# A change to a kernel

A Trainium2 kernel in raw Bass for eight cores. Each change is traced through the code before it is run; then its result is given, and at the end why.

## The inputs

From the reference program:

~~~python
kernel_name = 'mk_rec_standalone_d1_rec_r8_da559a'
_drawn_inputs = setup_inputs
def setup_inputs(seed: int=0):
    np.random.seed(seed)
    _w = jnp.asarray
    def _rec_inputs():
        import jax
        import jax.numpy as jnp
        _rk = jax.random.key(seed)
        r_target_item = -9.80646e-05 + 1.00041 * jax.random.normal(jax.random.fold_in(_rk, 1), (2048, 128), jnp.float32)
        r_history_sequence = -9.97791e-05 + 0.999858 * jax.random.normal(jax.random.fold_in(_rk, 2), (2048, 200, 128), jnp.float32)
        r_mask = jax.random.randint(jax.random.fold_in(_rk, 3), (2048, 200), 0, 2, jnp.int32)
        return (r_target_item, r_history_sequence, r_mask)
    r_target_item, r_history_sequence, r_mask = _rec_inputs()
    def _L0_rec_setup():
        import jax, jax.numpy as jnp
        import numpy as np
        NUM_HEADS = 4
        HEAD_DIM = 32
        SCALE = HEAD_DIM ** 0.5
        key = jax.random.key(seed)
        ks = jax.random.split(key, 7)
        B, L, D = (512, 200, 128)
        return {'target_item': jax.random.normal(ks[0], (B, D), dtype=jnp.float32), 'history_sequence': jax.random.normal(ks[1], (B, L, D), dtype=jnp.float32), 'mask': jax.random.randint(ks[2], (B, L), 0, 2, dtype=jnp.int32), 'W_q': jax.random.normal(ks[3], (D, D), dtype=jnp.float32) * 0.05, 'W_k': jax.random.normal(ks[4], (D, D), dtype=jnp.float32) * 0.05, 'W_v': jax.random.normal(ks[5], (D, D), dtype=jnp.float32) * 0.05, 'W_o': jax.random.normal(ks[6], (D, D), dtype=jnp.float32) * 0.05}
    _L0_rec_all = _L0_rec_setup()
    _L0_rec_in = {k: v for k, v in _L0_rec_all.items() if k in ('W_q', 'W_k', 'W_v', 'W_o')}
    del _L0_rec_all
    return {'r_target_item': r_target_item, 'r_history_sequence': r_history_sequence, 'r_mask': r_mask, 'L0_rec_W_q': _L0_rec_in['W_q'], 'L0_rec_W_k': _L0_rec_in['W_k'], 'L0_rec_W_v': _L0_rec_in['W_v'], 'L0_rec_W_o': _L0_rec_in['W_o']}
def setup_inputs(seed=0):
    import zlib
    import numpy as np
    out = dict(_drawn_inputs(seed))
    spreads = {}
    factors = {}
    for name, (base, spread) in spreads.items():
        noise = np.random.default_rng([zlib.crc32(name.encode()), seed]).standard_normal(out[name].shape)
        drawn = base * np.exp(spread * noise) if base else spread * noise
        out[name] = jnp.asarray(drawn.astype(out[name].dtype))
    for name, factor in factors.items():
        out[name] = (out[name] * factor).astype(out[name].dtype)
    return out
~~~

## The kernel

This version passes the check below. Parts that the changes do not touch are left out, as marked.

~~~python
from contextlib import ExitStack
import concourse.bass as bass
from concourse import mybir
P = 128
TILES = 4
A = 4
PAIR = 2
J = 16
QUAD = P // A
GROUP = TILES * A * PAIR
LOADS = [(0, 4), (4, 8), (8, 11), (11, 13)]
FINE_LOADS = [(0, 2), (2, 4), (4, 6), (6, 8), (8, 10), (10, 12), (12, 13)]
NEG = -3.0e38
FLOOR = -1.0e37
def target_attention(nc, consts, hist, hist_end, mask, yT):
    F32 = mybir.dt.float32
    BF16 = mybir.dt.bfloat16
    I32 = mybir.dt.int32
    ALU = mybir.AluOpType
    ACT = mybir.ActivationFunctionType
    AX = mybir.AxisListType
    D, B = yT.shape
    L = mask.shape[1]
    FULL = L // J
    T = FULL + 1
    END = L - FULL * J
    HD = QUAD
    H = D // HD
    NB = D // HD
    M = A * H * PAIR
    HB = H * PAIR
    S = T * QUAD
    GROUPS = B // GROUP
    CG = P // GROUP
    CHUNKS = B // P
    XBUFS = 4
    SCALE = HD ** 0.5
    STEP = P * TILES * D
    assert END * 2 == J and M == QUAD and GROUPS % XBUFS == 0
    WHOLE = GROUPS - 1
    UNITS = [(g, 0, T) for g in range(WHOLE)] + [(GROUPS - 1, 0, 8), (GROUPS - 1, 8, T)]
    A1, B1 = WHOLE, WHOLE + 1
    FINE = GROUPS - 2
    TURNED = [LOADS if g < FINE else FINE_LOADS for g in range(GROUPS)]
    def loads(g):
        return LOADS if g < FINE else FINE_LOADS
    WARM_UPS = 4
    NU = len(UNITS)
    PARTS = [[u for u in range(NU) if UNITS[u][0] == g] for g in range(GROUPS)]
    JOINED = [g for g in range(GROUPS) if len(PARTS[g]) > 1]
    def steps(u):
        return UNITS[u][1:]
    def last_of(u):
        g = UNITS[u][0]
        return g if u == PARTS[g][-1] else None
    def turned_until(g, t):
        return sum(len(TURNED[i]) for i in range(g)) + sum(t0 < t for t0, _ in TURNED[g])
    COPIES = [(tile, a) for tile in range(TILES) for a in range(A)]
    def act_copies(u):
        return {A1: COPIES[0:4], B1: COPIES[0:6]}.get(u, COPIES[0:8])
    def dve_copies(u):
        return {A1: COPIES[4:9], B1: COPIES[6:10]}.get(u, [])
    def pool_copies(u):
        return {A1: COPIES[9:16], B1: COPIES[10:16]}.get(u, COPIES[8:16])
    ctx = ExitStack()
    with ctx:
        def sb(name, shape, dt=F32):
            return ctx.enter_context(nc.sbuf_tensor(name, shape, dt))
        def bank(name):
            return ctx.enter_context(nc.psum_tensor(name, [P, 512], F32))
        def sem(name):
            return ctx.enter_context(nc.semaphore(name))
# ... lines 73 to 78 left out
        negmax = sb("negmax", [P, NU])
        total = sb("total", [P, NU])
        inverse = sb("inverse", [P, GROUPS])
        group_negmax = sb("group_negmax", [P, GROUPS])
        rescale = sb("rescale", [P, NU])
        rescaled = sb("rescaled", [P, NU])
        group_total = sb("group_total", [P, GROUPS])
        factor = sb("factor", [P, NU])
        ctx_part = [sb(f"ctx_part{n}", [P, D]) for n in range(len(JOINED))]
        ctx_rows = [sb(f"ctx_rows{k}", [P, D]) for k in range(2)]
        ctxT = sb("ctxT", [P, GROUPS, TILES * A, H, PAIR])
        y_out = sb("y_out", [P, B])
        mask_in = sb("mask_in", [P, CHUNKS, L], I32)
        masked = [sb(f"masked{c}", [P, T, PAIR, J], BF16) for c in range(CHUNKS)]
        picks = sb("picks", [P, CG * TILES, A, H, PAIR], BF16)
# ... lines 94 to 97 left out
        outW = sb("outW", [P, H, D])
# ... lines 99 to 103 left out
        ps_scores = [bank(f"ps_scores{k}") for k in range(2)]
        ps_ctx = [bank(f"ps_ctx{k}") for k in range(4)]
        ps_trans = bank("ps_trans")
        ps_y = bank("ps_y")
# ... lines 108 to 132 left out
        uT_ready = sem("uT_ready")
# ... lines 134 to 137 left out
        negmax_ready = sem("negmax_ready")
        exp_ready = sem("exp_ready")
        probsT_ready = sem("probsT_ready")
# ... lines 141 to 143 left out
        weights_by_dve = sem("weights_by_dve")
        ctx_ready = sem("ctx_ready")
        joint_step = sem("joint_step")
        group_negmax_ready = sem("group_negmax_ready")
        rescale_ready = sem("rescale_ready")
        factor_ready = sem("factor_ready")
        part_scaled = sem("part_scaled")
        ctx_by_act = sem("ctx_by_act")
        ctx_by_dve = sem("ctx_by_dve")
        ctxT_ready = sem("ctxT_ready")
        ctxT_copied = sem("ctxT_copied")
        y_ready = sem("y_ready")
        y_copied = sem("y_copied")
        y_stored = sem("y_stored")
        def make_masked(engine, c):
            for b2 in range(PAIR):
                engine.tensor_scalar(masked[c][:, 0:FULL, b2, :],
                                     mask_in[:, c, 0:FULL * J].rearrange("p (t j) -> p t j", j=J), 0.0,
                                     wrong_half[:, b2:b2 + 1], ALU.is_equal, ALU.max)
                last = engine.tensor_scalar(masked[c][:, FULL, b2, 0:J:2], mask_in[:, c, FULL * J:L], 0.0,
                                            wrong_half[:, b2:b2 + 1], ALU.is_equal, ALU.max)
            return last
        def ctx_bank(u):
            return ps_ctx[u % 4][:, 0:D]
        def score_columns(u):
            t0, t1 = steps(u)
            return slice(S - (t1 - t0) * QUAD, S)
        def trans_columns(g):
            return ps_scores[A1 % 2][:, 0:P] if g == GROUPS - 1 else ps_trans[:, 0:P]
        def wait_ctx_rows(engine, g):
            if g in JOINED:
                engine.wait_ge(ctx_by_dve, JOINED.index(g) + 1)
            else:
                engine.wait_ge(ctx_by_act, g + 1)
        PROJECTED = [(0, 3), (3, GROUPS)]
        STORED_EARLY = PROJECTED[-1][0] * GROUP
        block = ctx.enter_context(nc.Block())
        @block.sync
        def _(sp):
            def load(g, i):
                k, (t0, t1) = g % XBUFS, loads(g)[i]
                whole = min(t1, FULL)
                loaded = x_loaded[k][i] if g < FINE else fine_loaded[g - FINE][i]
                if whole > t0:
                    rows = hist[g][t0 * STEP:whole * STEP].rearrange("(p f) -> p f", p=P)
                    sp.dma_start(x[k][:, t0:whole].rearrange("p t s d -> p (t s d)"), rows).then_inc(loaded, 16)
                if t1 == T:
                    if g < XBUFS:
                        sp.wait_ge(x_end_zeroed, k + 1)
                    sp.dma_start(x[k][0:P:2, FULL], hist_end[g]).then_inc(loaded, 16)
            sp.dma_start(packed, consts).then_inc(consts_loaded, 16)
            load(0, 0)
            sp.dma_start(mask_in[:], mask.rearrange("(c p) l -> p c l", p=P)).then_inc(mask_loaded, 16)
            for i in range(1, len(loads(0))):
                load(0, i)
            for g in range(1, GROUPS):
                if g == XBUFS - 1:
                    sp.wait_ge(scores_ready, 1)
                    sp.wait_ge(outW_ready, 1)
                    sp.wait_ge(keys_ready, CG + 1)
                if g >= XBUFS:
                    sp.wait_ge(ctx_ready, PARTS[g - XBUFS][-1] + 1)
                for i in range(len(loads(g))):
                    load(g, i)
            sp.wait_ge(y_copied, len(PROJECTED) - 1)
            sp.dma_start(yT[:, 0:STORED_EARLY], y_out[:, 0:STORED_EARLY]).then_inc(y_stored, 16)
            sp.wait_ge(y_copied, len(PROJECTED))
            sp.dma_start(yT[:, STORED_EARLY:B], y_out[:, STORED_EARLY:B]).then_inc(y_stored, 16)
            sp.wait_ge(y_stored, 32)
        @block.gpsimd
        def _(pool):
            nc.gpsimd.memset(ident[:], 0.0).then_inc(ident_zeroed, 1)
            pool.wait_ge(ident_zeroed, 1)
            nc.gpsimd.affine_select(out=ident[:], in_=ident[:], compare_op=ALU.not_equal, fill=1.0, base=0,
                                    pattern=[[-1, P]], channel_multiplier=1).then_inc(ident_ready, 1)
            nc.gpsimd.memset(picks[:], 0.0).then_inc(picks_zeroed, 1)
            nc.gpsimd.memset(x[0][:, FULL], 0.0).then_inc(x_end_zeroed, 1)
            for c in range(CHUNKS):
                nc.gpsimd.memset(masked[c][:], 1.0).then_inc(masked_set, 1)
            pool.wait_ge(picks_zeroed, 1)
            for b2 in range(PAIR):
                view = picks[:, :, :, :, b2]
                nc.gpsimd.affine_select(out=view, in_=view, compare_op=ALU.not_equal, fill=NEG, base=-b2,
                                        pattern=[[-A * PAIR, CG * TILES], [-PAIR, A], [0, H]],
                                        channel_multiplier=1).then_inc(picks_ready, 1)
            for k in range(1, XBUFS):
                nc.gpsimd.memset(x[k][:, FULL], 0.0).then_inc(x_end_zeroed, 1)
            nc.gpsimd.memset(weights[1][:], 0.0).then_inc(weights_zeroed, 1)
            for c in range(1, CHUNKS):
                nc.gpsimd.memset(keys[c][:], 0.0).then_inc(keys_zeroed, 1)
            pool.wait_ge(mask_loaded, 16)
            pool.wait_ge(masked_set, CHUNKS)
            pool.wait_ge(wrong_half_ready, PAIR)
            make_masked(nc.gpsimd, 1).then_inc(masked_ready[1], 1)
            pool.wait_ge(weights_zeroed, 2)
            pool.wait_ge(masked_ready[1], 1)
            for u in range(NU):
                pool.wait_ge(probsT_ready, u + 1)
                if u >= 2:
                    pool.wait_ge(ctx_ready, u - 1)
                t0, t1 = steps(u)
                for tile, a in pool_copies(u):
                    last = nc.gpsimd.tensor_copy(weights[u % 2][QUAD * a:QUAD * (a + 1), t0:t1, tile, a, :],
                                                 probsT[u % 2][QUAD * tile:QUAD * (tile + 1), t0:t1, a, :])
                last.then_inc(weights_by_pool, 1)
        @block.vector
        def _(dve):
            def transpose_rows(g, t0, t1):
                k = g % XBUFS
                load = sum(end <= t0 for _, end in loads(g))
                if g >= FINE:
                    dve.wait_ge(fine_loaded[g - FINE][load], 16)
                else:
                    dve.wait_ge(x_loaded[k][load], (g // XBUFS + 1) * (32 if t1 == T else 16))
                if t0 == 0 and g >= 2:
                    dve.wait_ge(scores_ready, PARTS[g - 2][-1] + 1)
                nc.vector.transpose(xT[g % 2][:, t0:t1].rearrange("p t s b j -> p (t s b j)"),
                                    x[k][:, t0:t1].rearrange("p t s d -> p (t s d)")).then_inc(xT_ready, 1)
            def take_max(u):
                dve.wait_ge(scores_ready, u + 1)
                nc.vector.reduce_max(negmax[:, u:u + 1], ps_scores[u % 2][:, score_columns(u).start:S + 1], AX.X,
                                     negate=True).then_inc(negmax_ready, 1)
            def transpose_probs(u):
                t0, t1 = steps(u)
                dve.wait_ge(exp_ready, u + 1)
                if u >= 2:
                    dve.wait_ge(weights_by_act, u - 1)
                    dve.wait_ge(weights_by_pool, u - 1)
                nc.vector.transpose(probsT[u % 2][:, t0:t1].rearrange("p t a m -> p (t a m)"),
                                    probs[u % 2][:, t0:t1].rearrange("p t j -> p (t j)")).then_inc(probsT_ready, 1)
                g = last_of(u)
                if g is not None and g not in JOINED:
                    nc.vector.reciprocal(inverse[:, g:g + 1], total[:, u:u + 1]).then_inc(inverse_ready, 1)
            def copy_weights(u):
                t0, t1 = steps(u)
                dve.wait_ge(probsT_ready, u + 1)
                dve.wait_ge(ctx_ready, u - 1)
                for tile, a in dve_copies(u):
                    last = nc.vector.tensor_copy(weights[u % 2][QUAD * a:QUAD * (a + 1), t0:t1, tile, a, :],
                                                 probsT[u % 2][QUAD * tile:QUAD * (tile + 1), t0:t1, a, :])
                last.then_inc(weights_by_dve, 1)
            def joint_max(g):
                parts = slice(PARTS[g][0], PARTS[g][-1] + 1)
                dve.wait_ge(negmax_ready, PARTS[g][-1] + 1)
                nc.vector.tensor_reduce(group_negmax[:, g:g + 1], negmax[:, parts], AX.X,
                                        ALU.min).then_inc(group_negmax_ready, 1)
            def joint_factors(g, step):
                n = JOINED.index(g)
                parts = slice(PARTS[g][0], PARTS[g][-1] + 1)
                u0, u1 = PARTS[g]
                if step == 0:
                    dve.wait_ge(rescale_ready, n + 1)
                    dve.wait_ge(exp_ready, u0 + 1)
                    nc.vector.tensor_tensor(rescaled[:, u0:u0 + 1], rescale[:, u0:u0 + 1], total[:, u0:u0 + 1],
                                            ALU.mult).then_inc(joint_step, 1)
                if step == 1:
                    dve.wait_ge(joint_step, 3 * n + 1)
                    dve.wait_ge(exp_ready, u1 + 1)
                    nc.vector.scalar_tensor_tensor(group_total[:, g:g + 1], rescale[:, u1:u1 + 1], total[:, u1:u1 + 1],
                                                   rescaled[:, u0:u0 + 1], ALU.mult, ALU.add).then_inc(joint_step, 1)
                if step == 2:
                    dve.wait_ge(joint_step, 3 * n + 2)
                    nc.vector.reciprocal(inverse[:, g:g + 1], group_total[:, g:g + 1]).then_inc(joint_step, 1)
                if step == 3:
                    dve.wait_ge(joint_step, 3 * n + 3)
                    nc.vector.tensor_scalar(factor[:, parts], rescale[:, parts], inverse[:, g:g + 1], None,
                                            ALU.mult).then_inc(factor_ready, 1)
            def join_parts(g):
                n = JOINED.index(g)
                acc = ctx_part[n]
                done = sum(len(PARTS[i]) - 1 for i in JOINED[:n])
                dve.wait_ge(part_scaled, done + 1)
                if g >= 2:
                    dve.wait_ge(ctxT_ready, g - 1)
                for u in PARTS[g][1:]:
                    dve.wait_ge(ctx_ready, u + 1)
                    last = u == PARTS[g][-1]
                    if u != PARTS[g][1]:
                        dve.wait_ge(part_scaled, done + u - PARTS[g][0])
                    op = nc.vector.scalar_tensor_tensor(ctx_rows[g % 2][:] if last else acc[:], ctx_bank(u),
                                                        factor[:, u:u + 1], acc[:], ALU.mult, ALU.add)
                    op.then_inc(ctx_by_dve if last else part_scaled, 1)
            def transpose_u(c):
                dve.wait_ge(u_ready, c + 1)
                nc.vector.transpose(uT[c], ps_u[c][:]).then_inc(uT_ready, 1)
            def set_floor(k):
                nc.vector.memset(ps_scores[k][:, S:S + 1], FLOOR).then_inc(floor_set, 1)
            nc.vector.memset(zeros[:], 0.0).then_inc(zeros_ready, 1)
            nc.vector.memset(keys[0][:], 0.0).then_inc(keys_zeroed, 1)
            nc.vector.memset(weights[0][:], 0.0).then_inc(weights_zeroed, 1)
            set_floor(0)
            dve.wait_ge(ident_ready, 1)
            for b2 in range(PAIR):
                nc.vector.reduce_sum(wrong_half[:, b2:b2 + 1], ident[:, 1 - b2:P:PAIR],
                                     AX.X).then_inc(wrong_half_ready, 1)
            first, second, *rest = TURNED[0]
            transpose_rows(0, *first)
# ... lines 341 to 358 left out
            G2, G1 = GROUPS - 2, GROUPS - 1
            for t0, t1 in TURNED[G2]:
                transpose_rows(G2, t0, t1)
                if t1 == 4:
                    take_max(G2 - 1)
                if t1 == 8:
                    transpose_probs(G2 - 1)
            first, second, *rest, fifth = TURNED[G1]
            transpose_rows(G1, *first)
            take_max(G2)
            transpose_rows(G1, *second)
            transpose_probs(G2)
            for t0, t1 in rest[:-1]:
                transpose_rows(G1, t0, t1)
            take_max(A1)
            transpose_rows(G1, *rest[-1])
            transpose_probs(A1)
            transpose_rows(G1, *fifth)
            take_max(B1)
            joint_max(G1)
            copy_weights(A1)
            joint_factors(G1, 0)
            transpose_probs(B1)
            copy_weights(B1)
            joint_factors(G1, 1)
            joint_factors(G1, 2)
            joint_factors(G1, 3)
            join_parts(G1)
        @block.scalar
        def _(act):
            def exponential(u):
                t0, t1 = steps(u)
                act.wait_ge(negmax_ready, u + 1)
                if u >= 2:
                    act.wait_ge(probsT_ready, u - 1)
                nc.scalar.activation(probs[u % 2][:, t0:t1].rearrange("p t j -> p (t j)"),
                                     ps_scores[u % 2][:, score_columns(u)], ACT.Exp, bias=negmax[:, u:u + 1],
                                     accum_out=total[:, u:u + 1]).then_inc(exp_ready, 1)
            def copy_weights(u, first=0, end=None):
                copies = act_copies(u)
                end = len(copies) if end is None else end
                if first == 0:
                    act.wait_ge(probsT_ready, u + 1)
                    if u < 2:
                        act.wait_ge(weights_zeroed, 2)
                    else:
                        act.wait_ge(ctx_ready, u - 1)
                t0, t1 = steps(u)
                for tile, a in copies[first:end]:
                    last = nc.scalar.copy(weights[u % 2][QUAD * a:QUAD * (a + 1), t0:t1, tile, a, :],
                                          probsT[u % 2][QUAD * tile:QUAD * (tile + 1), t0:t1, a, :])
                if end == len(copies):
                    last.then_inc(weights_by_act, 1)
            def rescale_parts(g):
                parts = slice(PARTS[g][0], PARTS[g][-1] + 1)
                act.wait_ge(group_negmax_ready, JOINED.index(g) + 1)
                nc.scalar.activation(rescale[:, parts], negmax[:, parts], ACT.Exp, bias=group_negmax[:, g:g + 1],
                                     scale=-1.0).then_inc(rescale_ready, 1)
            def scale_first_part(g):
                u, n = PARTS[g][0], JOINED.index(g)
                act.wait_ge(ctx_ready, u + 1)
                act.wait_ge(factor_ready, n + 1)
                nc.scalar.activation(ctx_part[n][:], ctx_bank(u), ACT.Copy,
                                     scale=factor[:, u:u + 1]).then_inc(part_scaled, 1)
            def normalize_ctx(g):
                u = PARTS[g][0]
                act.wait_ge(ctx_ready, u + 1)
                act.wait_ge(inverse_ready, g + 1)
                if g >= 2:
                    act.wait_ge(ctxT_ready, g - 1)
                nc.scalar.activation(ctx_rows[g % 2][:], ctx_bank(u), ACT.Copy,
                                     scale=inverse[:, g:g + 1]).then_inc(ctx_by_act, 1)
            def copy_ctxT(g):
                act.wait_ge(ctxT_ready, g + 1)
                nc.scalar.copy(ctxT[:, g].rearrange("p n h b -> p (n h b)"), trans_columns(g)).then_inc(ctxT_copied, 1)
            def copy_y(n):
                cols = slice(GROUP * PROJECTED[n][0], GROUP * PROJECTED[n][1])
                act.wait_ge(y_ready, n + 1)
                nc.scalar.copy(y_out[:, cols], ps_y[:, cols]).then_inc(y_copied, 1)
            def copy_targetT(c):
                act.wait_ge(tgtT_ready, 1)
                nc.scalar.copy(tgtT[c][:], ps_trans[:, P * c:P * (c + 1)].rearrange(
                    "p (n a b) -> p a n b", a=A, b=PAIR)).then_inc(tgtT_copied, 1)
            def place_keys(c, groups):
                rows_of = range(groups[0] * TILES, (groups[-1] + 1) * TILES)
# ... lines 444 to 463 left out
            for h in range(H):
                last = nc.scalar.copy(outW[:, h, :], ps_product[h][:, 0:D])
            last.then_inc(outW_ready, 1)
            for gc in range(1, CG):
                place_keys(0, [gc])
            act.wait_ge(uT_ready, 2)
            place_keys(1, range(CG))
            for u in range(WHOLE - 1):
# ... lines 472 to 474 left out
                copy_weights(u)
                if u >= 1:
                    normalize_ctx(u - 1)
            copy_y(0)
            copy_ctxT(WHOLE - 3)
            exponential(WHOLE - 1)
            copy_weights(WHOLE - 1)
            normalize_ctx(WHOLE - 2)
            copy_ctxT(WHOLE - 2)
            exponential(A1)
            copy_weights(A1, 0, 2)
            exponential(B1)
            rescale_parts(GROUPS - 1)
            copy_weights(A1, 2)
            copy_weights(B1)
            normalize_ctx(WHOLE - 1)
            scale_first_part(GROUPS - 1)
            copy_ctxT(WHOLE - 1)
            copy_ctxT(GROUPS - 1)
            copy_y(1)
        @block.tensor
        def _(pe):
            def landing(n):
                pe.br(f"onward_{n}")
                nc.switch_body(f"landing_{n}", valid_engines=[mybir.EngineType.PE])
                pe.wait_ge(ident_ready, 1)
                pe.br(f"returned_{n}")
                nc.switch_body(f"onward_{n}", valid_engines=[mybir.EngineType.PE])
            def visit(n):
                pe.br(f"landing_{n}")
                nc.switch_body(f"returned_{n}", valid_engines=[mybir.EngineType.PE])
# ... lines 506 to 508 left out
            def mask_scores(u):
                g = UNITS[u][0]
                c, gc = g // CG, g % CG
                t0, t1 = steps(u)
                if t0 == 0 and g <= CG:
                    pe.wait_ge(keys_ready, g + 1)
                if t0 == 0 and gc == 0:
                    pe.wait_ge(masked_ready[c], 1)
                if u < 2:
                    pe.wait_ge(floor_set, u + 1)
                if u >= 2:
                    pe.wait_ge(exp_ready, u - 1)
                nc.tensor.matmul(ps_scores[u % 2][:, score_columns(u)],
                                 picks[:, gc * TILES:(gc + 1) * TILES].rearrange("p n a h b -> p (n a h b)"),
                                 masked[c][:, t0:t1].rearrange("p t b j -> p (t b j)"),
                                 start=True, stop=False)
            def scores(u, s0, s1):
                g = UNITS[u][0]
                c, gc = g // CG, g % CG
                t0, t1 = steps(u)
                cols = score_columns(u)
                span = slice(cols.start + (s0 - t0) * QUAD, cols.start + (s1 - t0) * QUAD)
                pe.wait_ge(xT_ready, turned_until(g, s1))
                for b in range(NB):
                    for tile in range(TILES):
                        last = nc.tensor.matmul(ps_scores[u % 2][QUAD * tile:QUAD * (tile + 1), span],
                                                keys[c][:, b, gc * TILES + tile].rearrange("p a h i -> p (a h i)"),
                                                xT[g % 2][:, s0:s1, tile, b, :], start=False,
                                                stop=(s1 == t1 and b == NB - 1), tile_position=(0, QUAD * tile))
                if s1 == t1:
                    last.then_inc(scores_ready, 1)
            def weighted(u, s0, s1):
                g = UNITS[u][0]
                t0, t1 = steps(u)
                if u == 0:
                    pe.wait_ge(outW_ready, 1)
                if s0 == t0:
                    pe.wait_ge(weights_by_act, u + 1)
                    pe.wait_ge(weights_by_pool, u + 1)
                    if dve_copies(u):
                        pe.wait_ge(weights_by_dve, u - A1 + 1)
                for t in range(s0, s1):
                    for tile in range(TILES):
                        op = nc.tensor.matmul(ctx_bank(u)[QUAD * tile:QUAD * (tile + 1), :],
                                              weights[u % 2][:, t, tile].rearrange("p a m -> p (a m)"),
                                              x[g % XBUFS][:, t, tile, :],
                                              start=(t == t0), stop=(t == t1 - 1), tile_position=(0, QUAD * tile))
                if s1 == t1:
                    op.then_inc(ctx_ready, 1)
            def transpose_ctx(g):
                wait_ctx_rows(pe, g)
                if g == GROUPS - 1:
                    pe.wait_ge(exp_ready, A1 + 1)
                elif g >= 1:
                    pe.wait_ge(ctxT_copied, g)
                nc.tensor.transpose(trans_columns(g), ctx_rows[g % 2][:], ident[:]).then_inc(ctxT_ready, 1)
            def project(n):
                g0, g1 = PROJECTED[n]
                pe.wait_ge(ctxT_copied, g1)
                if n == 0:
                    pe.wait_ge(uT_ready, 1)
                else:
                    pe.wait_ge(y_copied, n)
                for h in range(H):
                    last = nc.tensor.matmul(ps_y[:, GROUP * g0:GROUP * g1], outW[:, h, :], ctxT[:, g0:g1, :, h, :],
                                            start=(h == 0), stop=(h == H - 1))
                last.then_inc(y_ready, 1)
            visit(2)
            pe.wait_ge(ident_ready, 1)
            pe.wait_ge(consts_loaded, 16)
            for c in range(CHUNKS):
                last = nc.tensor.transpose(ps_trans[:, P * c:P * (c + 1)], tgt[:, c, :], ident[:])
            last.then_inc(tgtT_ready, 1)
            for h in range(H):
                rows = slice(HD * h, HD * (h + 1))
                nc.tensor.matmul(ps_product[h][:, 0:D], wq[rows, :], wk[rows, :], start=True, stop=True,
                                 tile_position=(HD * h, 0)).then_inc(score_product_ready, 1)
            pe.wait_ge(scoreW_ready, 1)
            for c in range(CHUNKS):
                pe.wait_ge(tgtT_copied, c + 1)
                nc.tensor.matmul(ps_u[c][:], tgtT[c][:].rearrange("p a n b -> p (a n b)"), scoreW,
                                 start=True, stop=True).then_inc(u_ready, 1)
            nc.tensor.transpose(ps_trans[:, 2 * P:3 * P], wo, ident[:]).then_inc(woT_ready, 1)
            pe.wait_ge(zeros_ready, 1)
            pe.wait_ge(uT_ready, 1)
            keep_busy(WARM_UPS, ps_y[:, 0:256])
            pe.wait_ge(woT_copied, 1)
            for h in range(H):
                rows = slice(HD * h, HD * (h + 1))
                last = nc.tensor.matmul(ps_product[h][:, 0:D], wv[rows, :], woT[rows, :], start=True, stop=True,
                                        tile_position=(HD * h, 0))
            last.then_inc(out_product_ready, 1)
            pe.wait_ge(picks_ready, PAIR)
            visit(3)
            for u in range(WHOLE - 1):
                if u == WHOLE - 2:
                    project(0)
                mask_scores(u)
                scores(u, 0, T)
                visit(4 + u)
# ... lines 609 to 612 left out
                if u >= 1:
                    weighted(u - 1, 0, 7)
                    if u < WHOLE - 2:
                        pe.wait_ge(xT_ready, turned_until(u + 1, 8))
                    weighted(u - 1, 7, T)
            landing(WHOLE - 1)
            mask_scores(WHOLE - 1)
            scores(WHOLE - 1, 0, 8)
            mask_scores(A1)
            scores(WHOLE - 1, 8, 12)
            scores(WHOLE - 1, 12, T)
            transpose_ctx(WHOLE - 3)
            weighted(WHOLE - 2, 0, 8)
            landing(7)
            weighted(WHOLE - 2, 8, T)
            scores(A1, 0, 4)
            mask_scores(B1)
            scores(A1, 4, 8)
            transpose_ctx(WHOLE - 2)
            weighted(WHOLE - 1, 0, 2)
            landing(8)
            scores(B1, 8, 10)
            weighted(WHOLE - 1, 2, 5)
            scores(B1, 10, 12)
            weighted(WHOLE - 1, 5, 6)
            landing(9)
            scores(B1, 12, T)
            weighted(WHOLE - 1, 6, T)
            weighted(A1, 0, 8)
            weighted(B1, 8, T)
            transpose_ctx(WHOLE - 1)
            transpose_ctx(GROUPS - 1)
            project(1)
NCORES = 8
def kernel(r_target_item, r_history_sequence, r_mask, L0_rec_W_q, L0_rec_W_k, L0_rec_W_v, L0_rec_W_o):
    import numpy as np
    from concourse.bass_utils import run_bass_kernel_spmd
    target, history, mask = (np.asarray(a) for a in (r_target_item, r_history_sequence, r_mask))
    b, l, d = history.shape
    rows = b // NCORES
# ... lines 653 to 660 left out
    end = np.ascontiguousarray(h[..., full:, :].transpose(0, 1, 3, 4, 2, 5)).reshape(
        NCORES, rows // GROUP, A * PAIR * (l - full), TILES, d)
    maps = []
    for i in range(NCORES):
        part = slice(i * rows, (i + 1) * rows)
        consts = np.concatenate([L0_rec_W_q, L0_rec_W_k, L0_rec_W_v, L0_rec_W_o, *target[part].reshape(-1, P, d)], axis=1)
        maps.append({"consts": np.ascontiguousarray(consts), "hist": main[i], "hist_end": end[i],
                     "mask": np.ascontiguousarray(mask[part])})
    nc = bass.Bass("TRN2", target_bir_lowering=False)
    args = [nc.dram_tensor(name, a.shape, mybir.dt.from_np(a.dtype), kind="ExternalInput").ap()
            for name, a in maps[0].items()]
    yT = nc.dram_tensor("yT", (d, rows), mybir.dt.float32, kind="ExternalOutput").ap()
    target_attention(nc, *args, yT)
    results = run_bass_kernel_spmd(nc, maps, core_ids=list(range(NCORES))).results
    return np.concatenate([np.ascontiguousarray(results[i]["yT"].T) for i in range(NCORES)], axis=0)
~~~

## The check

Each version is built for the chip and then run in the instruction-level simulator with its race detector on. The run must end, and the outputs must be finite and agree with the reference within bounds. A version can fail by a data race, a semaphore race, a deadlock, NaN or inf, wrong values, a read of memory that it has not written, or a refusal by the build. The simulator fills memory that was never written with NaN and refuses most reads of bytes that still belong to an earlier tile. The race detector takes semaphore waits and drains, with what follows from them, as order. Queue order serves between TensorE's matmuls and transposes, except in the row-tile case below; on another engine it does not order a compute instruction's write after an earlier compute instruction's read, whatever the distance. It also counts as data races, when nothing orders them, two engines on one PSUM bank and 32-partition quadrant, reads included; two matmuls from different row tiles of one tiling mode into one bank and quadrant; and two Pool instructions in which different Q7 cores both read or both write the same 16 partitions, the cores being counted from each operand's start partition. A wait on an engine's compute instruction covers its earlier compute instructions. Most reads of SBUF or PSUM bytes last written under another tensor's name are refused, padding included.

## Change 1, to the kernel above

~~~diff
--- before.py
+++ after.py
@@ -10,17 +10,18 @@
 GROUP = TILES * A * PAIR
 LOADS = [(0, 4), (4, 8), (8, 11), (11, 13)]
 FINE_LOADS = [(0, 2), (2, 4), (4, 6), (6, 8), (8, 10), (10, 12), (12, 13)]
+PROJECTED = 3
 NEG = -3.0e38
 FLOOR = -1.0e37
-def target_attention(nc, consts, hist, hist_end, mask, yT):
+def target_attention(nc, consts, hist, hist_end, mask, yT, y_rows):
     F32 = mybir.dt.float32
     BF16 = mybir.dt.bfloat16
     I32 = mybir.dt.int32
     ALU = mybir.AluOpType
     ACT = mybir.ActivationFunctionType
     AX = mybir.AxisListType
-    D, B = yT.shape
-    L = mask.shape[1]
+    D = yT.shape[0]
+    B, L = mask.shape
     FULL = L // J
     T = FULL + 1
     END = L - FULL * J
@@ -44,6 +45,8 @@
     TURNED = [LOADS if g < FINE else FINE_LOADS for g in range(GROUPS)]
     def loads(g):
         return LOADS if g < FINE else FINE_LOADS
+    BY_ROWS = [(PROJECTED, 6), (6, GROUPS)]
+    TURNED_COLUMNS = PROJECTED * GROUP
     WARM_UPS = 4
     NU = len(UNITS)
     PARTS = [[u for u in range(NU) if UNITS[u][0] == g] for g in range(GROUPS)]
@@ -57,11 +60,11 @@
         return sum(len(TURNED[i]) for i in range(g)) + sum(t0 < t for t0, _ in TURNED[g])
     COPIES = [(tile, a) for tile in range(TILES) for a in range(A)]
     def act_copies(u):
-        return {A1: COPIES[0:4], B1: COPIES[0:6]}.get(u, COPIES[0:8])
+        return {A1: COPIES[0:5], B1: COPIES[0:6]}.get(u, COPIES[0:8])
     def dve_copies(u):
-        return {A1: COPIES[4:9], B1: COPIES[6:10]}.get(u, [])
+        return {A1: COPIES[5:10], B1: COPIES[6:10]}.get(u, [])
     def pool_copies(u):
-        return {A1: COPIES[9:16], B1: COPIES[10:16]}.get(u, COPIES[8:16])
+        return {A1: COPIES[10:16], B1: COPIES[10:16]}.get(u, COPIES[8:16])
     ctx = ExitStack()
     with ctx:
         def sb(name, shape, dt=F32):
@@ -79,15 +82,14 @@
         negmax = sb("negmax", [P, NU])
         total = sb("total", [P, NU])
         inverse = sb("inverse", [P, GROUPS])
-        group_negmax = sb("group_negmax", [P, GROUPS])
         rescale = sb("rescale", [P, NU])
-        rescaled = sb("rescaled", [P, NU])
         group_total = sb("group_total", [P, GROUPS])
         factor = sb("factor", [P, NU])
         ctx_part = [sb(f"ctx_part{n}", [P, D]) for n in range(len(JOINED))]
         ctx_rows = [sb(f"ctx_rows{k}", [P, D]) for k in range(2)]
-        ctxT = sb("ctxT", [P, GROUPS, TILES * A, H, PAIR])
-        y_out = sb("y_out", [P, B])
+        ctxT = sb("ctxT", [P, H, GROUPS, TILES * A, PAIR])
+        y_out = sb("y_out", [P, TURNED_COLUMNS])
+        y_part = [sb(f"y_part{n}", [(g1 - g0) * GROUP, D]) for n, (g0, g1) in enumerate(BY_ROWS)]
         mask_in = sb("mask_in", [P, CHUNKS, L], I32)
         masked = [sb(f"masked{c}", [P, T, PAIR, J], BF16) for c in range(CHUNKS)]
         picks = sb("picks", [P, CG * TILES, A, H, PAIR], BF16)
@@ -144,7 +146,7 @@
         weights_by_dve = sem("weights_by_dve")
         ctx_ready = sem("ctx_ready")
         joint_step = sem("joint_step")
-        group_negmax_ready = sem("group_negmax_ready")
+        running_max_set = sem("running_max_set")
         rescale_ready = sem("rescale_ready")
         factor_ready = sem("factor_ready")
         part_scaled = sem("part_scaled")
@@ -154,6 +156,8 @@
         ctxT_copied = sem("ctxT_copied")
         y_ready = sem("y_ready")
         y_copied = sem("y_copied")
+        part_ready = [sem(f"part_ready{n}") for n in range(len(BY_ROWS))]
+        part_copied = [sem(f"part_copied{n}") for n in range(len(BY_ROWS))]
         y_stored = sem("y_stored")
         def make_masked(engine, c):
             for b2 in range(PAIR):
@@ -163,6 +167,9 @@
                 last = engine.tensor_scalar(masked[c][:, FULL, b2, 0:J:2], mask_in[:, c, FULL * J:L], 0.0,
                                             wrong_half[:, b2:b2 + 1], ALU.is_equal, ALU.max)
             return last
+        def part_bank(n):
+            g0, g1 = BY_ROWS[n]
+            return [ps_y, ps_ctx[(WHOLE - 2) % 4]][n][0:(g1 - g0) * GROUP, D * (1 - n) * 2:D * (1 - n) * 2 + D]
         def ctx_bank(u):
             return ps_ctx[u % 4][:, 0:D]
         def score_columns(u):
@@ -175,8 +182,6 @@
                 engine.wait_ge(ctx_by_dve, JOINED.index(g) + 1)
             else:
                 engine.wait_ge(ctx_by_act, g + 1)
-        PROJECTED = [(0, 3), (3, GROUPS)]
-        STORED_EARLY = PROJECTED[-1][0] * GROUP
         block = ctx.enter_context(nc.Block())
         @block.sync
         def _(sp):
@@ -205,11 +210,13 @@
                     sp.wait_ge(ctx_ready, PARTS[g - XBUFS][-1] + 1)
                 for i in range(len(loads(g))):
                     load(g, i)
-            sp.wait_ge(y_copied, len(PROJECTED) - 1)
-            sp.dma_start(yT[:, 0:STORED_EARLY], y_out[:, 0:STORED_EARLY]).then_inc(y_stored, 16)
-            sp.wait_ge(y_copied, len(PROJECTED))
-            sp.dma_start(yT[:, STORED_EARLY:B], y_out[:, STORED_EARLY:B]).then_inc(y_stored, 16)
-            sp.wait_ge(y_stored, 32)
+            sp.wait_ge(y_copied, 1)
+            sp.dma_start(yT, y_out[:]).then_inc(y_stored, 16)
+            for n, (g0, g1) in enumerate(BY_ROWS):
+                rows = slice((g0 - PROJECTED) * GROUP, (g1 - PROJECTED) * GROUP)
+                sp.wait_ge(part_copied[n], 1)
+                sp.dma_start(y_rows[rows], y_part[n][:]).then_inc(y_stored, 16)
+            sp.wait_ge(y_stored, 16 * (1 + len(BY_ROWS)))
         @block.gpsimd
         def _(pool):
             nc.gpsimd.memset(ident[:], 0.0).then_inc(ident_zeroed, 1)
@@ -261,6 +268,8 @@
                                     x[k][:, t0:t1].rearrange("p t s d -> p (t s d)")).then_inc(xT_ready, 1)
             def take_max(u):
                 dve.wait_ge(scores_ready, u + 1)
+                if u == B1:
+                    dve.wait_ge(running_max_set, 1)
                 nc.vector.reduce_max(negmax[:, u:u + 1], ps_scores[u % 2][:, score_columns(u).start:S + 1], AX.X,
                                      negate=True).then_inc(negmax_ready, 1)
             def transpose_probs(u):
@@ -274,55 +283,50 @@
                 g = last_of(u)
                 if g is not None and g not in JOINED:
                     nc.vector.reciprocal(inverse[:, g:g + 1], total[:, u:u + 1]).then_inc(inverse_ready, 1)
-            def copy_weights(u):
-                t0, t1 = steps(u)
-                dve.wait_ge(probsT_ready, u + 1)
-                dve.wait_ge(ctx_ready, u - 1)
-                for tile, a in dve_copies(u):
+            def copy_weights(u, first=0, end=None):
+                copies = dve_copies(u)
+                end = len(copies) if end is None else end
+                t0, t1 = steps(u)
+                if first == 0:
+                    dve.wait_ge(probsT_ready, u + 1)
+                    dve.wait_ge(ctx_ready, u - 1)
+                for tile, a in copies[first:end]:
                     last = nc.vector.tensor_copy(weights[u % 2][QUAD * a:QUAD * (a + 1), t0:t1, tile, a, :],
                                                  probsT[u % 2][QUAD * tile:QUAD * (tile + 1), t0:t1, a, :])
-                last.then_inc(weights_by_dve, 1)
-            def joint_max(g):
-                parts = slice(PARTS[g][0], PARTS[g][-1] + 1)
-                dve.wait_ge(negmax_ready, PARTS[g][-1] + 1)
-                nc.vector.tensor_reduce(group_negmax[:, g:g + 1], negmax[:, parts], AX.X,
-                                        ALU.min).then_inc(group_negmax_ready, 1)
+                if end == len(copies):
+                    last.then_inc(weights_by_dve, 1)
+            def hand_on_max(u):
+                dve.wait_ge(negmax_ready, u + 1)
+                nc.vector.tensor_scalar(ps_scores[(u + 1) % 2][:, S:S + 1], negmax[:, u:u + 1], -1.0, None,
+                                        ALU.mult).then_inc(running_max_set, 1)
             def joint_factors(g, step):
                 n = JOINED.index(g)
-                parts = slice(PARTS[g][0], PARTS[g][-1] + 1)
                 u0, u1 = PARTS[g]
                 if step == 0:
                     dve.wait_ge(rescale_ready, n + 1)
-                    dve.wait_ge(exp_ready, u0 + 1)
-                    nc.vector.tensor_tensor(rescaled[:, u0:u0 + 1], rescale[:, u0:u0 + 1], total[:, u0:u0 + 1],
-                                            ALU.mult).then_inc(joint_step, 1)
+                    dve.wait_ge(exp_ready, u1 + 1)
+                    nc.vector.scalar_tensor_tensor(group_total[:, g:g + 1], rescale[:, u0:u0 + 1], total[:, u0:u0 + 1],
+                                                   total[:, u1:u1 + 1], ALU.mult, ALU.add).then_inc(joint_step, 1)
                 if step == 1:
-                    dve.wait_ge(joint_step, 3 * n + 1)
-                    dve.wait_ge(exp_ready, u1 + 1)
-                    nc.vector.scalar_tensor_tensor(group_total[:, g:g + 1], rescale[:, u1:u1 + 1], total[:, u1:u1 + 1],
-                                                   rescaled[:, u0:u0 + 1], ALU.mult, ALU.add).then_inc(joint_step, 1)
+                    dve.wait_ge(joint_step, 2 * n + 1)
+                    nc.vector.reciprocal(inverse[:, g:g + 1], group_total[:, g:g + 1]).then_inc(joint_step, 1)
                 if step == 2:
-                    dve.wait_ge(joint_step, 3 * n + 2)
-                    nc.vector.reciprocal(inverse[:, g:g + 1], group_total[:, g:g + 1]).then_inc(joint_step, 1)
-                if step == 3:
-                    dve.wait_ge(joint_step, 3 * n + 3)
-                    nc.vector.tensor_scalar(factor[:, parts], rescale[:, parts], inverse[:, g:g + 1], None,
+                    dve.wait_ge(joint_step, 2 * n + 2)
+                    nc.vector.tensor_scalar(factor[:, u0:u0 + 1], rescale[:, u0:u0 + 1], inverse[:, g:g + 1], None,
                                             ALU.mult).then_inc(factor_ready, 1)
             def join_parts(g):
                 n = JOINED.index(g)
-                acc = ctx_part[n]
-                done = sum(len(PARTS[i]) - 1 for i in JOINED[:n])
-                dve.wait_ge(part_scaled, done + 1)
+                u1 = PARTS[g][1]
+                dve.wait_ge(part_scaled, n + 1)
+                dve.wait_ge(joint_step, 2 * n + 2)
                 if g >= 2:
                     dve.wait_ge(ctxT_ready, g - 1)
-                for u in PARTS[g][1:]:
-                    dve.wait_ge(ctx_ready, u + 1)
-                    last = u == PARTS[g][-1]
-                    if u != PARTS[g][1]:
-                        dve.wait_ge(part_scaled, done + u - PARTS[g][0])
-                    op = nc.vector.scalar_tensor_tensor(ctx_rows[g % 2][:] if last else acc[:], ctx_bank(u),
-                                                        factor[:, u:u + 1], acc[:], ALU.mult, ALU.add)
-                    op.then_inc(ctx_by_dve if last else part_scaled, 1)
+                dve.wait_ge(ctx_ready, u1 + 1)
+                nc.vector.scalar_tensor_tensor(ctx_rows[g % 2][:], ctx_bank(u1), inverse[:, g:g + 1],
+                                               ctx_part[n][:], ALU.mult, ALU.add).then_inc(ctx_by_dve, 1)
+            def copy_part(n):
+                dve.wait_ge(part_ready[n], 1)
+                nc.vector.tensor_copy(y_part[n][:], part_bank(n)).then_inc(part_copied[n], 1)
             def transpose_u(c):
                 dve.wait_ge(u_ready, c + 1)
                 nc.vector.transpose(uT[c], ps_u[c][:]).then_inc(uT_ready, 1)
@@ -359,31 +363,31 @@
             G2, G1 = GROUPS - 2, GROUPS - 1
             for t0, t1 in TURNED[G2]:
                 transpose_rows(G2, t0, t1)
-                if t1 == 4:
+                if t1 == 6:
                     take_max(G2 - 1)
                 if t1 == 8:
                     transpose_probs(G2 - 1)
-            first, second, *rest, fifth = TURNED[G1]
+            take_max(G2)
+            first, *rest, sixth, seventh = TURNED[G1]
             transpose_rows(G1, *first)
-            take_max(G2)
-            transpose_rows(G1, *second)
             transpose_probs(G2)
-            for t0, t1 in rest[:-1]:
+            for t0, t1 in rest:
                 transpose_rows(G1, t0, t1)
             take_max(A1)
-            transpose_rows(G1, *rest[-1])
+            hand_on_max(A1)
+            transpose_rows(G1, *sixth)
             transpose_probs(A1)
-            transpose_rows(G1, *fifth)
+            transpose_rows(G1, *seventh)
+            copy_weights(A1, 0, 2)
             take_max(B1)
-            joint_max(G1)
-            copy_weights(A1)
-            joint_factors(G1, 0)
+            copy_weights(A1, 2)
             transpose_probs(B1)
             copy_weights(B1)
+            joint_factors(G1, 0)
             joint_factors(G1, 1)
             joint_factors(G1, 2)
-            joint_factors(G1, 3)
             join_parts(G1)
+            copy_part(0)
         @block.scalar
         def _(act):
             def exponential(u):
@@ -409,10 +413,10 @@
                                           probsT[u % 2][QUAD * tile:QUAD * (tile + 1), t0:t1, a, :])
                 if end == len(copies):
                     last.then_inc(weights_by_act, 1)
-            def rescale_parts(g):
-                parts = slice(PARTS[g][0], PARTS[g][-1] + 1)
-                act.wait_ge(group_negmax_ready, JOINED.index(g) + 1)
-                nc.scalar.activation(rescale[:, parts], negmax[:, parts], ACT.Exp, bias=group_negmax[:, g:g + 1],
+            def rescale_first_part(g):
+                u0, u1 = PARTS[g]
+                act.wait_ge(negmax_ready, u1 + 1)
+                nc.scalar.activation(rescale[:, u0:u0 + 1], negmax[:, u0:u0 + 1], ACT.Exp, bias=negmax[:, u1:u1 + 1],
                                      scale=-1.0).then_inc(rescale_ready, 1)
             def scale_first_part(g):
                 u, n = PARTS[g][0], JOINED.index(g)
@@ -430,11 +434,14 @@
                                      scale=inverse[:, g:g + 1]).then_inc(ctx_by_act, 1)
             def copy_ctxT(g):
                 act.wait_ge(ctxT_ready, g + 1)
-                nc.scalar.copy(ctxT[:, g].rearrange("p n h b -> p (n h b)"), trans_columns(g)).then_inc(ctxT_copied, 1)
-            def copy_y(n):
-                cols = slice(GROUP * PROJECTED[n][0], GROUP * PROJECTED[n][1])
-                act.wait_ge(y_ready, n + 1)
-                nc.scalar.copy(y_out[:, cols], ps_y[:, cols]).then_inc(y_copied, 1)
+                nc.scalar.copy(ctxT[:, :, g].rearrange("p h n b -> p n h b"),
+                               trans_columns(g).rearrange("p (n h b) -> p n h b", h=H, b=PAIR)).then_inc(ctxT_copied, 1)
+            def copy_y():
+                act.wait_ge(y_ready, 1)
+                nc.scalar.copy(y_out[:], ps_y[:, 0:TURNED_COLUMNS]).then_inc(y_copied, 1)
+            def copy_part(n):
+                act.wait_ge(part_ready[n], 1)
+                nc.scalar.copy(y_part[n][:], part_bank(n)).then_inc(part_copied[n], 1)
             def copy_targetT(c):
                 act.wait_ge(tgtT_ready, 1)
                 nc.scalar.copy(tgtT[c][:], ps_trans[:, P * c:P * (c + 1)].rearrange(
@@ -475,23 +482,22 @@
                 copy_weights(u)
                 if u >= 1:
                     normalize_ctx(u - 1)
-            copy_y(0)
+            copy_y()
+            exponential(WHOLE - 1)
             copy_ctxT(WHOLE - 3)
-            exponential(WHOLE - 1)
             copy_weights(WHOLE - 1)
             normalize_ctx(WHOLE - 2)
             copy_ctxT(WHOLE - 2)
             exponential(A1)
-            copy_weights(A1, 0, 2)
+            copy_weights(A1)
             exponential(B1)
-            rescale_parts(GROUPS - 1)
-            copy_weights(A1, 2)
+            rescale_first_part(GROUPS - 1)
+            normalize_ctx(WHOLE - 1)
             copy_weights(B1)
-            normalize_ctx(WHOLE - 1)
             scale_first_part(GROUPS - 1)
             copy_ctxT(WHOLE - 1)
             copy_ctxT(GROUPS - 1)
-            copy_y(1)
+            copy_part(1)
         @block.tensor
         def _(pe):
             def landing(n):
@@ -562,17 +568,23 @@
                 elif g >= 1:
                     pe.wait_ge(ctxT_copied, g)
                 nc.tensor.transpose(trans_columns(g), ctx_rows[g % 2][:], ident[:]).then_inc(ctxT_ready, 1)
-            def project(n):
-                g0, g1 = PROJECTED[n]
-                pe.wait_ge(ctxT_copied, g1)
-                if n == 0:
-                    pe.wait_ge(uT_ready, 1)
-                else:
-                    pe.wait_ge(y_copied, n)
+            def project():
+                pe.wait_ge(ctxT_copied, PROJECTED)
+                pe.wait_ge(uT_ready, 1)
                 for h in range(H):
-                    last = nc.tensor.matmul(ps_y[:, GROUP * g0:GROUP * g1], outW[:, h, :], ctxT[:, g0:g1, :, h, :],
+                    last = nc.tensor.matmul(ps_y[:, 0:TURNED_COLUMNS], outW[:, h, :], ctxT[:, h, 0:PROJECTED],
                                             start=(h == 0), stop=(h == H - 1))
                 last.then_inc(y_ready, 1)
+            def project_rows(n, h0, h1):
+                g0, g1 = BY_ROWS[n]
+                if h0 == 0:
+                    pe.wait_ge(ctxT_copied, g1)
+                    pe.wait_ge(y_copied, 1)
+                for h in range(h0, h1):
+                    last = nc.tensor.matmul(part_bank(n), ctxT[:, h, g0:g1].rearrange("p g n b -> p (g n b)"), outW[:, h, :],
+                                            start=(h == 0), stop=(h == H - 1))
+                if h1 == H:
+                    last.then_inc(part_ready[n], 1)
             visit(2)
             pe.wait_ge(ident_ready, 1)
             pe.wait_ge(consts_loaded, 16)
@@ -602,7 +614,7 @@
             visit(3)
             for u in range(WHOLE - 1):
                 if u == WHOLE - 2:
-                    project(0)
+                    project()
                 mask_scores(u)
                 scores(u, 0, T)
                 visit(4 + u)
@@ -618,31 +630,37 @@
             landing(WHOLE - 1)
             mask_scores(WHOLE - 1)
             scores(WHOLE - 1, 0, 8)
+            scores(WHOLE - 1, 8, 10)
             mask_scores(A1)
-            scores(WHOLE - 1, 8, 12)
+            scores(WHOLE - 1, 10, 12)
             scores(WHOLE - 1, 12, T)
             transpose_ctx(WHOLE - 3)
             weighted(WHOLE - 2, 0, 8)
             landing(7)
             weighted(WHOLE - 2, 8, T)
             scores(A1, 0, 4)
+            scores(A1, 4, 6)
             mask_scores(B1)
-            scores(A1, 4, 8)
+            weighted(WHOLE - 1, 0, 2)
+            scores(A1, 6, 8)
             transpose_ctx(WHOLE - 2)
-            weighted(WHOLE - 1, 0, 2)
+            weighted(WHOLE - 1, 2, 4)
             landing(8)
             scores(B1, 8, 10)
-            weighted(WHOLE - 1, 2, 5)
+            weighted(WHOLE - 1, 4, 8)
             scores(B1, 10, 12)
-            weighted(WHOLE - 1, 5, 6)
+            weighted(WHOLE - 1, 8, 9)
             landing(9)
             scores(B1, 12, T)
-            weighted(WHOLE - 1, 6, T)
+            weighted(WHOLE - 1, 9, T)
+            project_rows(0, 0, 2)
             weighted(A1, 0, 8)
             weighted(B1, 8, T)
             transpose_ctx(WHOLE - 1)
+            project_rows(0, 2, 3)
             transpose_ctx(GROUPS - 1)
-            project(1)
+            project_rows(0, 3, H)
+            project_rows(1, 0, H)
 NCORES = 8
 def kernel(r_target_item, r_history_sequence, r_mask, L0_rec_W_q, L0_rec_W_k, L0_rec_W_v, L0_rec_W_o):
     import numpy as np
@@ -669,7 +687,10 @@
     nc = bass.Bass("TRN2", target_bir_lowering=False)
     args = [nc.dram_tensor(name, a.shape, mybir.dt.from_np(a.dtype), kind="ExternalInput").ap()
             for name, a in maps[0].items()]
-    yT = nc.dram_tensor("yT", (d, rows), mybir.dt.float32, kind="ExternalOutput").ap()
-    target_attention(nc, *args, yT)
+    turned = PROJECTED * GROUP
+    yT = nc.dram_tensor("yT", (d, turned), mybir.dt.float32, kind="ExternalOutput").ap()
+    y_rows = nc.dram_tensor("y_rows", (rows - turned, d), mybir.dt.float32, kind="ExternalOutput").ap()
+    target_attention(nc, *args, yT, y_rows)
     results = run_bass_kernel_spmd(nc, maps, core_ids=list(range(NCORES))).results
-    return np.concatenate([np.ascontiguousarray(results[i]["yT"].T) for i in range(NCORES)], axis=0)
+    return np.concatenate([part for i in range(NCORES) for part in
+                           (np.ascontiguousarray(results[i]["yT"].T), results[i]["y_rows"])], axis=0)
~~~

### Trace

**Step 1. Hunks in order.**
- Constants: `PROJECTED` becomes 3. `y_rows` is a new output. B comes from `mask.shape`. `BY_ROWS` and `TURNED_COLUMNS` are new.
- Copy shares: A1 becomes ACT 0:5, DVE 5:10, Pool 10:16.
- SBUF: `group_negmax` and `rescaled` go. `ctxT` becomes [P,H,GROUPS,16,2], `y_out` shrinks, `y_part` is added.
- Semaphores: `running_max_set`, `part_ready` and `part_copied` arrive; `group_negmax_ready` goes.
- `part_bank` places row outputs in ps_y and ps_ctx[1].
- SP: one store of yT and two of `y_rows`.
- DVE: `take_max` gains a wait, `copy_weights` is split, and `hand_on_max` writes PSUM column S. The joint factors lose a step, `join_parts` is simplified, `copy_part` is added, and the tail is reordered.
- ACT: `rescale_first_part`, `copy_ctxT` in the new layout, `copy_y` and `copy_part` are new or altered, and the tail is reordered.
- PE: `project` and `project_rows`, with the tail reordered.
- Host: two outputs are concatenated.

**Step 2. Numbers.** B=256, GROUP=32, GROUPS=8, T=13, S=416, H=4, WHOLE=7, A1=7, B1=8, NU=9. Units 0..6 are whole groups; unit 7 is group 7 steps 0..8, and unit 8 is steps 8..13. TURNED_COLUMNS=96, and BY_ROWS=[(3,6),(6,8)], so the parts have 96 and 64 rows. Groups 0..5 have 4 transposes each; groups 6 and 7 have 7 each. Parts of `keep_busy`, `place_keys` and `kernel`, and the loop body at lines 609 to 612, are left out.

**Step 3. Copy shares.** For A1, 0:5, 5:10 and 10:16 cover all sixteen copies without overlap; B1 is unchanged. DVE increments `weights_by_dve` only when `end == len(copies)`, so the call (A1,0,2) adds nothing and (A1,2) adds one. `weighted(A1)` waits for 1 and `weighted(B1)` for 2. Consistent.

**Step 4. Is the new ctxT layout the same data?** `trans_columns(g)` holds (n h b). `copy_ctxT` writes `ctxT[:, :, g]`, rearranged to p n h b, so each value lands at [h,g,n,b]. `project` reads `ctxT[:, h, 0:PROJECTED]`, which is 96 contiguous columns for `ps_y[:, 0:96]`. `project_rows` uses the 96 or 64 columns in (g n b) order as the stationary operand, so the output has 96 or 64 partitions and 128 columns. The product is the transpose of the former one with the same row order. The host concatenates yT.T (rows 0..95) with `y_rows` (96..255). Shapes agree.

**Step 5. PSUM of the projections.** `part_bank(0)` is ps_y[0:96, 256:384]. Its start flag at h==0 clears the bank's bits, and `pe.wait_ge(y_copied, 1)` puts ACT's read of the first projection before it. The groups of matmuls put in between go to ps_ctx, ps_trans and ps_scores, so h=2 and h=3 still accumulate. `part_bank(1)` is `ps_ctx[5 % 4]`, bank 1. Units 6, 7 and 8 use banks 2, 3 and 0. Bank 1's last reader is `normalize_ctx(5)`, on ACT before `copy_ctxT(7)`, and `ctxT_copied` >= 8 is awaited. Both parts are read only after `part_ready[n]`. These accesses are ordered.

**Step 6. Do the joint sums hold?** With column S of ps_scores[0] holding the A1 maximum, negmax[8] is minus the joint maximum. Then rescale[7]=exp(m7−m), the total is rescale*total[7]+total[8], and factor[7] is rescale*inverse. Part B is scaled by inverse in `join_parts`. `joint_step` reaches 1 and then 2, matching the waits 2n+1 and 2n+2. `rescale_first_part` waits `negmax_ready` >= 9. The arithmetic is right provided column S is written properly.

**Step 7. Who else touches ps_scores[0] around `hand_on_max(A1)`?** The write is `nc.vector.tensor_scalar(ps_scores[(u + 1) % 2][:, S:S + 1], ...)` with u=7: bank ps_scores[0], column 416, all four quadrants. The operand is legal: fp32 into PSUM from SBUF. Before it, DVE waits `negmax_ready` >= 8, whose maximum itself waited for `scores_ready` >= 8. That increment comes from `scores(A1, 6, 8)`, which PE issues after `mask_scores(B1)`. So the mask matmul into ps_scores[0] is ordered before the write. `mask_scores(B1)` waited for `exp_ready` >= 7, so ACT's read of unit 6 is also earlier. The preceding side closes.

**Step 8. What is the next PE access to that bank?** After `scores(A1, 6, 8)`, PE issues `transpose_ctx(5)`, `weighted(6,2,4)`, `landing(8)` and `scores(B1, 8, 10)`. The last writes `ps_scores[u % 2][QUAD * tile:..., span]` with u=8, which is ps_scores[0] in every quadrant. Columns start at S−5*32=256, so they differ from 416, but the bank is the same. Is it behind the DVE write? Its only wait is `pe.wait_ge(xT_ready, turned_until(g, s1))`. turned_until(7,10) = 6*4+7+5 = 36.

DVE's tail splits group 7 by `first, *rest, sixth, seventh`. first is (0,2); rest is (2,4),(4,6),(6,8),(8,10); sixth is (10,12). The 36th transpose is (8,10), in the `rest` loop, before `take_max(A1)` and `hand_on_max(A1)`. Count 36 is thus reached earlier and says nothing about the write. Only `scores(B1, 10, 12)`, needing 37, lies behind the transpose after `hand_on_max`.

**Step 9. Could another wait supply the edge?** `transpose_ctx(5)` waits for `ctx_by_act` >= 6 and `ctxT_copied` >= 5. These come from ACT's `normalize_ctx(5)` and `copy_ctxT(4)`, both before `exponential(A1)`. The ACT work there depends on DVE only up to transpose_probs(6). `weighted(6)` needs `weights_by_act` and `weights_by_pool` >= 7, which rest on probsT 7, also before `take_max(A1)`. `landing` waits only for `ident_ready`. `running_max_set` is awaited solely in `take_max(B1)`, on DVE itself. No edge leads from the DVE write to these matmuls. In the other direction, DVE awaits only scores(A1), which precedes them. So the two are unordered.

The Trainium skill's PSUM page states that a different address in the same bank and quadrant still collides between a TensorE write and a VectorE write. The race detector counts exactly that pair.

**Step 10. Remaining places.** For hangs: `take_max(6)` now precedes group 7's transposes, while `scores(6)` needs only group 6's rows, and `mask_scores(A1)` needs `exp_ready` 6. ACT's `exponential(6)` before `copy_ctxT(4)` blocks nothing that `scores(6)` needs. DVE's first A1 copies need `ctx_ready` 6, from weighted(5), which precedes scores(A1) on PE. No cycle appears. SP waits 16*3=48 against three stores. `y_part` is written wholly before its store. SBUF change is small.

**Step 11. Weighing.** The build and arithmetic appear sound. The certain fault by order analysis is `hand_on_max(A1)` on ps_scores[0] against the `scores(B1, 8, 10)` matmuls in the same bank and quadrants, with no semaphore path either way. It does not depend on the schedule, because the detector goes by order. A data race is the forecast first failure.

Verdict before the run: it fails with a data race (chance of passing: 5 in 100).

### Result

The version failed with a data race.

~~~text
PsumBankConflict: PSUM bank conflict (core 0): DVE WRITE(ps_scores0) and the earlier PE WRITE(ps_scores0) both use PSUM bank 0, partitions 0-31, and nothing orders them: the earlier instruction is PE instruction #585 and engine DVE is only synchronized with PE instructions through #563.
Prior Instruction I-1309 :  PE Matmult out=[dt.float32@ps_scores0_set+256:[[512, 32], [1, 64]]] in=[dt.float32@xT1_set+4192:[[6656, 128], [512, 2], [1, 32]], dt.float32@keys1_set+1920:[[2048, 128], [1, 32]]] start_tensor_calc=False stop_tensor_calc=False tile_size=(128, 32) tile_position=(0, 0) 
Current Instruction I-374 : DVE TensorScalarPtr out=[dt.float32@ps_scores0_set+416:[[512, 128], [1, 1]]] in=[dt.float32@negmax_set+7:[[9, 128], [1, 1]], -1] op0=AluOpType.mult reverse0=False op1=AluOpType.bypass reverse1=False apply_transpose=False is_tensor_scalar_addr=False is_scalar_tensor_tensor=False is_tensor_tensor_scan=False negate_second_output=False  update:S[running_max_set]++1
~~~

## Trying a fix

Steps 7 to 9 already found this. I-374 is `hand_on_max(A1)` writing column 416; I-1309, PE #585, is a `scores(B1, 8, 10)` matmul in columns 256 to 319. DVE's knowledge ends at #563. `scores(B1, 8, 10)` needs `running_max_set`, its first access to that bank after the write.

~~~diff
--- before.py
+++ after.py
@@ -647,4 +647,5 @@
             weighted(WHOLE - 1, 2, 4)
             landing(8)
+            pe.wait_ge(running_max_set, 1)
             scores(B1, 8, 10)
             weighted(WHOLE - 1, 4, 8)
~~~

The wait puts all B1 score matmuls after the column write, whose own wait already puts `mask_scores(B1)` before it. No cycle should arise: `hand_on_max(A1)` needs `scores_ready` 8 and 35 or 36 transposes of rows, all served by PE work issued earlier. One increment meets one count. The main risk is a fault hidden behind this one in the reordered tail or the row projections; their bank reuse and waits recount cleanly. Chance of passing: 88 in 100.

The patched version passed the check.

The run confirms that `pe.wait_ge(running_max_set, 1)` closes the conflict and that no second fault which the check can see stood behind it; the patched version was not run on a chip. It cures the fault and keeps the whole change, giving up only the freedom of PE to run `scores(B1, 8, 10)`, and what its queue holds behind it, before the handed-on maximum. Of the transposes of rows, `scores_ready` 8 needs 35, and 36 stand before the write in DVE's queue. Moving `take_max(A1)` and `hand_on_max(A1)` before the (8,10) transpose should also serve, untried.

## Why change 1 failed

The deciding rule is the detector's, one PSUM bank and quadrant for two engines, and the Trainium skill's PSUM page states the same: disjoint columns still collide. In the printed lines, before the change, DVE wrote column S only in `set_floor`, which `mask_scores` awaits through `floor_set`, and otherwise only read the bank once `scores_ready` had counted the unit's last matmul.

By that page a chip is at risk too: an overlap raises `PSUM_COLLISION`, and the VectorE write is mostly dropped, which could leave FLOOR in column S.

The trace in hindsight. Steps 7 to 9 decided it: 7 ordered everything before the write, 8 found `scores(B1, 8, 10)` with the count 36, and 9 found no other edge. Recounted: 6*4+7+5=36; first column 416-160=256; and after #563 come 1 instruction of `transpose_ctx(5)`, 8 of `weighted(6, 2, 4)` and 13 of `scores(B1, 8, 10)`, so 563+1+8+13=585. In step 8 `scores(B1, 12, T)`, needing 38, lies behind that transpose too. The failing run stopped at the conflict and settled neither step 10's cycles nor steps 4 to 6. The patched version differs from it by one wait and passed, which bears out the new layout, the row projections and the joint sums, and shows no cycle even with that wait added. Step 2 named only some of the left-out lines; the two deciding accesses and their waits are printed.

To carry over. When a change adds a VectorE or ScalarE access, read or write, to a PSUM bank that TensorE is still filling in pieces, find the TensorE accesses to that bank and quadrant on both sides of it. The earlier ones must be covered by a wait before the new access, and the next one must stand behind a wait, its own or an earlier one in PE's queue, that is met only after the new access; disjoint columns do not help.
